# A change to a kernel

A Trainium2 kernel in raw Bass. Each change is traced through the code before it is run; then its result is given, and at the end why.

## The inputs

From the reference program:

~~~python
kernel_name = 'mk_perceiver_d1_seqx_r4_047d55'
~~~

The reference program's inputs, by name, type and shape:

~~~text
x: float32 [2, 64, 512]
ctx_2048: float32 [2, 1024, 512]
mask_BxSxS2_ff0: float32 [2, 64, 1024]
L0_xattn_wq: float32 [512, 512]
L0_xattn_bq: float32 [512]
L0_xattn_wk: float32 [512, 512]
L0_xattn_bk: float32 [512]
L0_xattn_wv: float32 [512, 512]
L0_xattn_bv: float32 [512]
L0_xattn_wo: float32 [512, 512]
L0_xattn_bo: float32 [512]
L0_attn_Wkd: float32 [128, 512]
L0_attn_bkd: float32 [128]
L0_attn_Wqd: float32 [384, 512]
L0_attn_bqd: float32 [384]
L0_attn_Wku: float32 [2048, 128]
L0_attn_bku: float32 [2048]
L0_attn_Wvu: float32 [2048, 128]
L0_attn_bvu: float32 [2048]
L0_attn_Wqu: float32 [2048, 384]
L0_attn_bqu: float32 [2048]
L0_attn_Wkr: float32 [1024, 512]
L0_attn_bkr: float32 [1024]
L0_attn_Wqr: float32 [1024, 384]
L0_attn_bqr: float32 [1024]
L0_attn_Wo: float32 [512, 2048]
L0_attn_bo: float32 [512]
L0_ffn_gate_w: float32 [16, 512]
L0_ffn_gate_b: float32 [16]
L0_ffn_w1_shared: float32 [512, 352]
L0_ffn_w2_shared: float32 [352, 512]
L0_ffn_w3_shared: float32 [512, 352]
L0_ffn_w1_routed: float32 [16, 512, 352]
L0_ffn_w2_routed: float32 [16, 352, 512]
L0_ffn_w3_routed: float32 [16, 512, 352]
~~~

## The kernel

This version passes the check below. Parts that the changes do not touch are left out, as marked.

~~~python
from contextlib import ExitStack
import concourse.bass as bass
from concourse import mybir
F32 = mybir.dt.float32
F32R = mybir.dt.float32r
BF16 = mybir.dt.bfloat16
ALU = mybir.AluOpType
ACT = mybir.ActivationFunctionType
AX = mybir.AxisListType
P = 128
B, S, D = 2, 64, 512
KEYS = 1024
KT = D // P
XH, XD = 16, 32
NPAIR = XH // 2
H, DH, DR = 16, 128, 64
DQ = 384
QT = DQ // P
HG = 4
NE, TOPK, FH = 16, 4, 352
# ... lines 21 to 23 left out
ITEM = 2048
RAW = 3
# ... lines 26 to 33 left out
def build(nc, a, out):
    ctx = ExitStack()
    with ctx:
        def sb(name, shape, dt=F32):
            return ctx.enter_context(nc.sbuf_tensor(name, shape, dt))
        def sem(name):
            return ctx.enter_context(nc.semaphore(name))
        raw = sb("raw", [P, RAW, ITEM])
# ... lines 42 to 56 left out
        qT = area[:, 9216:11264].rearrange("p (h t) -> p h t", h=H)
        kT = area[:, 11264:13312].rearrange("p (h t) -> p h t", h=H)
# ... lines 59 to 68 left out
        e13 = [halves_of(g, 0, W13) for g in range(2)]
# ... lines 70 to 73 left out
        ob = sb("ob", [P, D])
        yT = [sb("yTh", [P, KT, P], F32R), sb("yTl", [P, KT, P], F32R)]
# ... lines 76 to 101 left out
        small = sb("small", [P, 64])
        rsum = sb("rsum", [P, 32])
# ... lines 104 to 118 left out
        proj = [ctx.enter_context(nc.psum_tensor(f"proj{i}", [P, 512], F32)) for i in range(2)]
# ... lines 120 to 123 left out
        up_ps = [misc[:, :], pvp[:, :]]
        sgp = [sps[:, 0:512], sps[:, 512:1024], tps[0][:, :], tps[1][:, :]]
        ptp = [misc[:, :], pvp[:, :]]
# ... lines 127 to 133 stand in the diff
        bo_in, bd_in, bom_in, mask1_in = sem("bo_in"), sem("bd_in"), sem("bom_in"), sem("mask1_in")
# ... lines 135 to 141 stand in the diff
        xq_ready, xqT_mm, xqT_ready = sem("xq_ready"), sem("xqT_mm"), sem("xqT_ready")
        wT_mm, wT_ready = sem("wT_mm"), sem("wT_ready")
        sw_mm, sw_row, diag = sem("sw_mm"), sem("sw_row"), sem("diag_ready")
        q_mm, q_ready, qT_mm, qd_ready = sem("q_mm"), sem("q_ready"), sem("qT_mm"), sem("qd_ready")
        proj_mm, k_out, v_out = sem("proj_mm"), sem("k_out"), sem("v_out")
        s_mm, s_red, nm_ready, e_done = sem("scores_mm"), sem("scores_reduced"), sem("neg_max"), sem("exp_done")
        t_mm, pt_a, pt_d, pv_mm, o_done = sem("t_mm"), sem("pt_act"), sem("pt_dve"), sem("pv_mm"), sem("o_done")
        y_ready, yT_mm, yTh_r, yTl_r = sem("y_ready"), sem("yT_mm"), sem("yTh_ready"), sem("yTl_ready")
        down_mm, down_r, cT_mm, cTh_r, cTl_r = sem("down_mm"), sem("down_ready"), sem("cT_mm"), sem("cTh_ready"), sem("cTl_ready")
        kr_mm, krn_r, kr_roped, krT_mm, krT_r = sem("kr_mm"), sem("krn_ready"), sem("kr_roped"), sem("krT_mm"), sem("krT_ready")
        qr_mm, qr_roped, qrT_mm, qrT_r = sem("qr_mm"), sem("qr_roped"), sem("qrT_mm"), sem("qrT_ready")
        up_mm, up_out, vu_mm, vu_out = sem("up_mm"), sem("up_out"), sem("vu_mm"), sem("vu_out")
        ms_mm, mmax, mneg, me_done, mp_r = sem("mla_scores_mm"), sem("mla_max"), sem("mla_neg_max"), sem("mla_exp"), sem("mla_probs")
        qr_zero2 = sem("qr_zero_odd")
        mt_mm, mt_r, ma_mm, ma_hi, ma_lo = sem("mla_pT_mm"), sem("mla_pT"), sem("mla_attn_mm"), sem("mla_attn_hi"), sem("mla_attn_lo")
        wo_mm = sem("wo_mm")
        yT32, gate_mm, gate_e, padded = sem("yT_f32"), sem("gate_mm"), sem("gate_exp"), sem("h3_padded")
        pad_ready, tri_ready, qr_zero = sem("pad_ready"), sem("tri_ready"), sem("qr_zero")
        e13_in = [sem(f"e13_in{g}") for g in range(ERAW)]
        e2_in = [sem(f"e2_in{g}") for g in range(ERAW)]
        f_hi13, f_lo13, f_hi2, f_lo2 = sem("f_hi13"), sem("f_lo13"), sem("f_hi2"), sem("f_lo2")
        f_h1, f_h2, f_h1c, f_v, f_silu, f_h3 = sem("f_h1_mm"), sem("f_h2_mm"), sem("f_h1_copied"), sem("f_product"), sem("f_silu"), sem("f_h3")
        f_t, f_thi, f_tlo, f_out = sem("f_t_mm"), sem("f_t_hi"), sem("f_t_lo"), sem("f_out_mm")
        res_ready, out_done = sem("result_ready"), sem("out_done")
        stream = [(a["wk"], ITEM), (a["ctx"][0], ITEM), (a["wv"], ITEM)] + [(a["ctx"][c], ITEM) for c in (1, 2, 3)]
        N_X = len(stream)
        stream += [(a["wd"], ITEM)] + [(a["wkr"][j], ITEM) for j in range(2)] + [(a["wku"], ITEM)]
        stream = stream[:-1] + [(a["wqr"][j], QT * 512) for j in range(2)] + [(a["wku"], ITEM), (a["wvu"], ITEM)]
        stream += [(a["wqu"][j], QT * 512) for j in range(4)] + [(a["wom"][j], ITEM) for j in range(4)]
        place = [wk_hl, wv_hl] + ring_hl
        order = [0, 2, 1, 3, 2, 3] + [1, 2, 0, 3, 1, 2, 0, 3, 1, 2, 3, 1, 2, 3, 1]
# ... lines 173 to 178 stand in the diff
        for u in range(NPAIR):
            parts.append(("V", 2 + u // 4, u % 4))
            if u:
                parts.append(("K", 2 + (u - 1) % 2, (u - 1) // 2))
        parts.append(("K", 3, 3))
        k_before = [sum(p[0] == "K" for p in parts[:n + 1]) for n in range(len(parts))]
        v_before = [sum(p[0] == "V" for p in parts[:n + 1]) for n in range(len(parts))]
        last_k = max(n for n, p in enumerate(parts) if p[0] == "K") + 1
        last_v = max(n for n, p in enumerate(parts) if p[0] == "V") + 1
        last_c = [max(n for n, p in enumerate(parts) if p[1] == c) + 1 for c in range(4)]
        freed = [(proj_mm, n) for n in (last_k, last_c[0], last_v, last_c[1], last_c[2], last_c[3])]
# ... lines 190 to 197 left out
        def _(sp):
            def item(q):
                if q >= RAW:
                    sp.wait_ge(lo_done, q - RAW + 1)
                sp.dma_start(raw[:, q % RAW, 0:stream[q][1]], stream[q][0]).then_inc(raw_in[q % RAW], 16)
            def expert(s, w1, w3, w2):
                sp.dma_start(eraw13[s][:, 0:KT * FH], w1.rearrange("(p k) n -> p (k n)", k=KT)).then_inc(e13_in[s], 16)
                sp.dma_start(eraw13[s][:, KT * FH:W13], w3.rearrange("(p k) n -> p (k n)", k=KT)).then_inc(e13_in[s], 16)
                sp.dma_start(eraw2[s][:, 0:2 * D].rearrange("p (t n) -> p t n", t=2),
                             w2[0:2 * P, :].rearrange("(t p) n -> p t n", p=P)).then_inc(e2_in[s], 16)
                sp.dma_start(eraw2[s][0:FH - 2 * P, 2 * D:3 * D], w2[2 * P:FH, :]).then_inc(e2_in[s], 16)
            def routed(s, n):
# ... lines 210 to 221 stand in the diff
            sp.dma_start(bias_b[:, :], rows(a["bv"])).then_inc(bv_in, 16)
            item(3)
            sp.dma_start(bias_a[:, :], rows(a["bq"])).then_inc(bq_in, 16)
            sp.dma_start(wo_raw, a["wo"]).then_inc(wo_in, 16)
            item(4)
            sp.dma_start(mask[0:S, :], a["mask"][0:S, :]).then_inc(mask_in, 16)
            sp.dma_start(mask[S:P, :], a["mask"][0:S, :]).then_inc(mask_in, 16)
            item(5)
            sp.dma_start(hbias[:, :, :], a["hbias"]).then_inc(small_in, 16)
            sp.dma_start(gw[:, :, :], a["gw"]).then_inc(small_in, 16)
            sp.dma_start(gb[:, :], rows(a["gb"])).then_inc(small_in, 16)
            sp.dma_start(rope[:, :, :], a["rope"]).then_inc(small_in, 16)
            for q in range(6, 13):
                item(q)
            sp.wait_ge(pad_ready, 2)
# ... lines 237 to 240 left out
            sp.wait_ge(pad_ready, 3)
            expert(2, a["w1r"][1], a["w3r"][1], a["w2r"][1])
            sp.wait_ge(pad_ready, 4)
# ... lines 244 to 248 left out
            sp.wait_ge(res_ready, 1)
            sp.dma_start(out, x[:, :]).then_inc(out_done, 16)
            sp.wait_ge(out_done, 16)
        def rotate(nceng, eng, t, b, step, base, done):
# ... lines 253 to 255 left out
            nceng.tensor_tensor(bv[:, :, 0:half], tv[:, :, half:DR],
                                rope[:, 1:2, 0:half].to_broadcast([P, H, half]), ALU.mult).then_inc(step, 1)
            nceng.tensor_tensor(bv[:, :, half:DR], tv[:, :, 0:half],
                                rope[:, 1:2, half:DR].to_broadcast([P, H, half]), ALU.mult).then_inc(step, 1)
            eng.wait_ge(step, base + 2)
            nceng.tensor_tensor(tv, tv, rope[:, 0:1, :].to_broadcast([P, H, DR]), ALU.mult).then_inc(step, 1)
            eng.wait_ge(step, base + 3)
            nceng.tensor_tensor(t, t, b, ALU.add).then_inc(done, 1)
        @block.gpsimd
        def _(gp):
            def inverse_deviation(n):
                gp.wait_ge(stats, n + 1)
                nc.gpsimd.tensor_scalar(small[:, 60:61], mv[:, 1:2], 1e-5, None, ALU.add).then_inc(vareps, 1)
                gp.wait_ge(vareps, n + 1)
                nc.gpsimd.tensor_tensor(small[:, 61:62], small[:, 60:61], power[:, :], ALU.pow).then_inc(rstd, 1)
# ... lines 271 to 285 left out
            nc.gpsimd.memset(cmask[S:P, 0:S], NEG).then_inc(consts, 1)
# ... lines 287 to 290 left out
            gp.dma_start(mask[0:S, :], a["mask"][S:P, :]).then_inc(mask1_in, 16)
            gp.dma_start(mask[S:P, :], a["mask"][S:P, :]).then_inc(mask1_in, 16)
# ... lines 293 to 296 left out
            gp.wait_ge(pv_mm, 2 * NPAIR)
            for i in range(2):
                nc.gpsimd.memset(eraw2[i][96:P, 2 * D:3 * D], 0.0).then_inc(pad_ready, 1)
            gp.wait_ge(pad_ready, 2)
# ... lines 301 to 308 left out
            gp.wait_ge(qrn_r, 2)
            rotate(nc.gpsimd, gp, qrn, qd[:, 1024:2048], ropeq_step, 0, qr_roped)
            gp.wait_ge(qr_roped, 1)
            nc.gpsimd.memset(qd[DR:P, 1024:2048], 0.0).then_inc(qr_zero, 1)
            gp.wait_ge(qr_zero, 1)
# ... lines 314 to 328 stand in the diff
            inverse_deviation(2)
            def lo2(n, g, s):
                gp.wait_ge(f_hi2, n + 1)
                nc.gpsimd.tensor_tensor(e2[g][1], eraw2[s], e2[g][0], ALU.subtract).then_inc(f_lo2, 1)
# ... lines 333 to 340 left out
        def _(act):
            def copy(o, i):
                return nc.scalar.activation(o, i, ACT.Copy)
            def slot_free(q):
                before = [p for p in range(q) if order[p] == order[q]]
                if before:
                    act.wait_ge(*freed[before[-1]])
            def hi(q):
                w = stream[q][1]
                act.wait_ge(raw_in[q % RAW], 16 * (q // RAW + 1))
                slot_free(q)
                copy(where[q][0][:, 0:w], raw[:, q % RAW, 0:w]).then_inc(hi_done, 1)
            def k_evac(n):
                _, c, g = parts[n]
                act.wait_ge(proj_mm, n + 1)
# ... lines 356 to 366 stand in the diff
            k_evac(ks[1])
            hi(3)
            k_evac(ks[2])
            k_evac(ks[3])
            def wT_evac(dst, n):
                for k2 in range(2):
                    act.wait_ge(wT_mm, 2 * n + k2 + 1)
                    copy(dst[:, 2 * k2:2 * k2 + 2, :].rearrange("p k n -> p (k n)"), tps[k2][:, :].bitcast(BF16)).then_inc(wT_ready, 1)
            hi(4)
# ... lines 376 to 380 left out
            def exp_pair(w):
                act.wait_ge(nm_ready, w + 1)
                s = sbuf[:, w % 3, :]
                nc.scalar.activation(s, s, ACT.Exp, bias=nmax[:, 16 + w:17 + w], accum_out=rsum[:, w:w + 1]).then_inc(e_done, 1)
            def pt_evac(w):
                act.wait_ge(t_mm, 2 * w + 1)
                if w >= 2:
                    act.wait_ge(pv_mm, w - 1)
                copy(ptbuf[:, w % 2, 0:512], tps[0][:, :]).then_inc(pt_a, 1)
# ... lines 390 to 407 left out
            def yT_hi(n):
                act.wait_ge(yT_mm, n)
                copy(yT[0][:, :, :].rearrange("p k t -> p (k t)"), misc[:, :]).then_inc(yTh_r, 1)
# ... lines 411 to 413 left out
            copy(cT[0][:, :, :].rearrange("p k t -> p (k t)"), misc[:, :]).then_inc(cTh_r, 1)
            hi(11)
            hi(12)
            hi(13)
            def up_stage(n):
                act.wait_ge(up_mm, n + 1)
                if n >= 2:
                    act.wait_ge(up_t, n - 1)
                copy(stage[n % 2], up_ps[n % 2]).then_inc(up_nat, 1)
            def value_evac(j):
                act.wait_ge(vu_mm, j + 1)
                copy(vm[:, 4 * j:4 * j + 4, :].rearrange("p h d -> p (h d)"), proj[j % 2][:, :]).then_inc(vu_out, 1)
# ... lines 426 to 453 stand in the diff
                    t = pg[g][:, P * i:P * (i + 1)]
                    nc.scalar.activation(t, t, ACT.Exp, bias=mst[:, 16 + HG * g + i:17 + HG * g + i], scale=M_SCALE,
                                         accum_out=mst[:, 32 + HG * g + i:33 + HG * g + i]).then_inc(me_done, 1)
            def latent_pT(g):
                act.wait_ge(mt_mm, g + 1)
                if g >= 2:
                    act.wait_ge(ma_mm, g - 1)
                copy(ptg[g % 2], ptp[g % 2]).then_inc(mt_r, 1)
            def attn_hi(g):
                act.wait_ge(ma_mm, g + 1)
                for i in range(HG):
                    h = HG * g + i
# ... lines 466 to 481 stand in the diff
                if half == 0:
                    act.wait_ge(e13_in[s], 32 * (turn + 1))
                    if not isinstance(n, int) or n >= 2:
                        act.wait_ge(f_h2, n - 1)
                c = slice(half * KT * FH, (half + 1) * KT * FH)
                copy(e13[g][0][:, c], eraw13[s][:, c]).then_inc(f_hi13, 1)
            def hi2(n, g, s, turn):
                act.wait_ge(e2_in[s], 32 * (turn + 1))
                if not isinstance(n, int) or n >= 2:
                    act.wait_ge(f_out, n - 1)
                copy(e2[g][0], eraw2[s]).then_inc(f_hi2, 1)
# ... lines 493 to 495 left out
            def t_hi(m):
                act.wait_ge(f_t, m + 1)
                copy(hT[0].rearrange("p k t -> p (k t)"), tps[0][:, 0:FP]).then_inc(f_thi, 1)
            def h1_copy(n, g, func=ACT.Copy):
                act.wait_ge(f_h1, n + 1)
                if not isinstance(n, int) or n >= 2:
                    act.wait_ge(f_h3, n - 1)
                nc.scalar.activation(h1c[g], proj[g][:, 0:FH], func).then_inc(f_h1c, 1)
# ... lines 504 to 537 left out
        def _(v):
            count = [0]
            def link(ins):
                count[0] += 1
                ins.then_inc(dve, 1)
                v.wait_ge(dve, count[0])
# ... lines 544 to 550 stand in the diff
                v.wait_ge(proj_mm, n + 1)
                nc.vector.tensor_tensor(vbuf[c // 2][:, (c % 2) * 4 + t, :], proj[n % 2][:, :], bias_b[:, :],
                                        ALU.add).then_inc(v_out, 1)
            def layer_norm(n):
                link(nc.vector.bn_stats(st[:, 0:6], x[:, :]))
                nc.vector.bn_aggr(mv[:, :], st[:, 0:6]).then_inc(stats, 1)
                normalise(n)
            def normalise(n):
                v.wait_ge(rstd, n + 1)
                nc.vector.tensor_scalar(y[:, :], x[:, :], mv[:, 0:1], small[:, 61:62], ALU.subtract, ALU.mult).then_inc(y_ready, 1)
# ... lines 561 to 565 left out
            def quantise_rows(src, n):
                scales(src, small[:, 32:33], small[:, 33 + n:34 + n], small[:, 35:36])
                link(nc.vector.tensor_scalar(tmp[:, :], src, small[:, 35:36], QMAX, ALU.mult, ALU.min))
                link(nc.vector.tensor_scalar(tmp[:, :], tmp[:, :], -QMAX, ROUND, ALU.max, ALU.add))
                nc.vector.tensor_scalar(xq[:, :], tmp[:, :], ROUND, None, ALU.subtract).then_inc(xq_ready, 1)
            def quantise_weights(src, dst, n, loaded, done):
# ... lines 572 to 577 left out
                nc.vector.tensor_scalar(dst, src, ROUND, None, ALU.subtract).then_inc(done, 1)
            def scale_row(n):
                for t in range(4):
                    nc.vector.tensor_scalar(dg[:, t, :], ident[:, :], small[:, 16 * n + 4 + t:16 * n + 5 + t], None,
# ... lines 582 to 587 left out
                nc.vector.tensor_copy(swrow[:, :], misc[:, :]).then_inc(sw_row, 1)
            def dequantise(n):
# ... lines 590 to 601 stand in the diff
            lo(2)
            quantise_weights(wq_raw, wq_int, 0, wq_in, wq_q)
            lo(3)
            vs = [n for n, p in enumerate(parts) if p[0] == "V"]
# ... lines 606 to 608 left out
            lo(4)
# ... lines 610 to 624 left out
            for r in range(4):
                rr = slice(XD * r, XD * (r + 1))
                for b in range(B):
                    dst = qdv[rr, b, :, :].rearrange("p (g two) q -> p g two q", two=2)[:, :, r // 2, (r % 2) * S:(r % 2 + 1) * S]
                    nc.vector.tensor_scalar(dst, mv4[rr, :, b, :], X_SCALE, None, ALU.mult).then_inc(qd_ready, 1)
# ... lines 630 to 638 left out
            def pt_evac(w):
                v.wait_ge(t_mm, 2 * w + 2)
# ... lines 641 to 656 stand in the diff
            v_evac(vq.pop(0))
            for u in range(NPAIR):
# ... lines 659 to 662 left out
                    v_evac(vq.pop(0))
            pt_evac(NPAIR - 2)
# ... lines 665 to 671 stand in the diff
            nc.vector.tensor_tensor(x[:, :], x[:, :], bias_a[:, :], ALU.add).then_inc(x_bias, 1)
            for u in range(2, NPAIR):
                reduce_pair(NPAIR + u)
# ... lines 675 to 685 stand in the diff
            nc.vector.tensor_tensor(x[:, :], x[:, :], tmp[:, :], ALU.add).then_inc(x_second, 1)
            v.wait_ge(x_second, 1)
            layer_norm(1)
            def yT_lo(n):
                v.wait_ge(yTh_r, n)
                nc.vector.tensor_tensor(yT[1][:, :, :].rearrange("p k t -> p (k t)"), misc[:, :],
                                        yT[0][:, :, :].rearrange("p k t -> p (k t)"), ALU.subtract).then_inc(yTl_r, 1)
            yT_lo(1)
            v.wait_ge(down_mm, 1)
            v.wait_ge(bd_in, 16)
            nc.vector.tensor_tensor(tmp[:, :], proj[0][:, :], bias_b[:, :], ALU.add).then_inc(down_r, 1)
            lo(10)
            v.wait_ge(cTh_r, 1)
            nc.vector.tensor_tensor(cT[1][:, :, :].rearrange("p k t -> p (k t)"), misc[:, :],
                                    cT[0][:, :, :].rearrange("p k t -> p (k t)"), ALU.subtract).then_inc(cTl_r, 1)
# ... lines 701 to 706 left out
            for j in range(2):
                v.wait_ge(qr_mm, j + 1)
                nc.vector.tensor_tensor(qrn[:, 512 * j:512 * (j + 1)], sps[:, 512 * j:512 * (j + 1)],
                                        brope[:, 1024 + 512 * j:1024 + 512 * (j + 1)], ALU.add).then_inc(qrn_r, 1)
                if j == 0:
                    lo(12)
            def up_evac(n, dst, which):
                v.wait_ge(up_t, n + 1)
                j = n % 4
                nc.vector.tensor_tensor(dst[:, 4 * j:4 * j + 4, :], tps[n % 2][:, :].rearrange("p (h t) -> p h t", h=4),
                                        hbias[:, which, 4 * j:4 * j + 4].unsqueeze(2).to_broadcast([P, 4, P]),
                                        ALU.add).then_inc(up_out, 1)
            v.wait_ge(small_in, 64)
            up_evac(0, kT, 0)
# ... lines 721 to 738 stand in the diff
                for i in range(HG):
                    c = slice(P * i, P * (i + 1))
                    nc.vector.tensor_tensor_reduce(pg[g][:, c], sgp[g][:, c], cmask[:, :], 1.0, -3e38, ALU.add, ALU.max,
                                                   accum_out=mst[:, HG * g + i:HG * g + i + 1]).then_inc(mmax, 1)
                v.wait_ge(mmax, HG * (g + 1))
                nc.vector.tensor_scalar(mst[:, 16 + HG * g:16 + HG * (g + 1)], mst[:, HG * g:HG * (g + 1)], -M_SCALE, None,
                                        ALU.mult).then_inc(mneg, 1)
            def latent_norm(g):
                v.wait_ge(me_done, HG * (g + 1))
                r = mst[:, 32 + HG * g:32 + HG * (g + 1)]
                link(nc.vector.reciprocal(r, r))
                pgv = pg[g].rearrange("p (h k) -> p h k", h=HG)
                nc.vector.tensor_tensor(pgv, pgv, r.unsqueeze(2).to_broadcast([P, HG, P]), ALU.mult).then_inc(mp_r, 1)
            def attn_lo(g):
                v.wait_ge(ma_hi, HG * (g + 1))
                for i in range(HG):
                    h = HG * g + i
                    nc.vector.scalar_tensor_tensor(attnT[1][:, h, :], proj[g % 2][:, P * i:P * (i + 1)], hbias[:, 2, h:h + 1],
                                                   attnT[0][:, h, :], ALU.add, ALU.subtract).then_inc(ma_lo, 1)
            def lo13(n, g, s, half):
                v.wait_ge(f_hi13, 2 * n + 1 + half)
                c = slice(half * KT * FH, (half + 1) * KT * FH)
# ... lines 761 to 774 stand in the diff
            lo(20)
            attn_lo(3)
# ... lines 777 to 779 left out
            link(nc.vector.tensor_tensor(x[:, :], wop[:, :], x[:, :], ALU.add))
            link(nc.vector.bn_stats(st[:, 0:6], x[:, :]))
# ... lines 782 to 806 left out
            for g in range(2):
                nc.vector.memset(h3[g][:, FH:FP], 0.0).then_inc(padded, 1)
            def product(m, g, out_t, done):
                v.wait_ge(f_h1c, m + 1)
                v.wait_ge(f_h2, m + 1)
                nc.vector.tensor_tensor(out_t, h1c[g], h2p[g], ALU.mult).then_inc(done, 1)
            def weigh(m, g):
# ... lines 814 to 817 left out
                nc.vector.tensor_scalar(h3[g][:, 0:FH], vv[g], col, None, ALU.mult).then_inc(f_h3, 1)
            def t_lo(m):
                v.wait_ge(f_thi, m + 1)
                nc.vector.tensor_tensor(hT[1].rearrange("p k t -> p (k t)"), tps[0][:, 0:FP],
                                        hT[0].rearrange("p k t -> p (k t)"), ALU.subtract).then_inc(f_tlo, 1)
# ... lines 823 to 844 left out
        def _(pe):
            def mm3(o, w, m, start, stop):
# ... lines 847 to 856 stand in the diff
                if n >= 2:
                    m = n - 2
# ... lines 859 to 861 left out
                        pe.wait_ge(v_out, v_before[m])
            def part(n):
# ... lines 864 to 877 stand in the diff
                        m = split(slot, lambda t: ktile(t, k, 0, CH, CH))
                    else:
                        w = split(slot, lambda t: ktile(t, k, P * j, P * (j + 1), CH))
                        m = split(wv_hl, lambda t: ktile(t, k, 0, D, D))
                    last = mm3(proj[n % 2][:, :], w, m, k == 0, k == KT - 1)
                last.then_inc(proj_mm, 1)
            def x_transposes(n):
                pe.wait_ge(xq_ready, n + 1)
                o = misc[:, 0:256].bitcast(BF16)
                for k in range(KT):
# ... lines 888 to 937 left out
            def p_transposes(w):
                pe.wait_ge(e_done, w + 1)
# ... lines 940 to 946 left out
            def values(w):
                b, u = w // NPAIR, w % NPAIR
                if w == NPAIR:
                    pe.wait_ge(o_done, 2)
# ... lines 951 to 955 left out
                last.then_inc(pv_mm, 1)
# ... lines 957 to 985 left out
                p_transposes(w - 1)
                values(w - 2)
# ... lines 988 to 993 stand in the diff
            integer_product(woT, 1)
            def y_transposes(n):
                pe.wait_ge(y_ready, n + 1)
                yv = y[:, :].rearrange("t (p k) -> t k p", k=KT)
                for k in range(KT):
# ... lines 999 to 1010 stand in the diff
                for k in range(KT):
                    last = mm3(sps[:, 512 * j:512 * (j + 1)], split(yT, lambda t: t[:, k, :]),
                               split(where[q], lambda t: ktile(t, k, 0, D, D)), k == 0, k == KT - 1)
# ... lines 1014 to 1028 left out
            def up_transposes(n):
                pe.wait_ge(up_nat, n + 1)
                if n >= 2:
                    pe.wait_ge(up_out, n - 1)
                for t in range(4):
                    last = nc.tensor.transpose(tps[n % 2][:, P * t:P * (t + 1)], stage[n % 2][:, P * t:P * (t + 1)], ident[:, :])
                last.then_inc(up_t, 1)
# ... lines 1036 to 1053 left out
            def query_up(j):
                q = WQU_Q + j
                wait_item(q)
                pe.wait_ge(up_nat, j + 3)
                for k in range(QT):
                    last = mm3(up_ps[j % 2], split(cT, lambda t: t[:, 1 + k, :]),
                               split(where[q], lambda t: ktile(t, k, 0, 512, 512)), k == 0, k == QT - 1)
                last.then_inc(up_mm, 1)
            def rope_transposes(t4, done):
                for i in range(2):
                    for t in range(4):
                        last = nc.tensor.transpose(proj[i][:, P * t:P * (t + 1)], t4[:, 512 * i + P * t:512 * i + P * (t + 1)], ident[:, :])
                    last.then_inc(done, 1)
            query_up(0)
            pe.wait_ge(kr_roped, 1)
            pe.wait_ge(vu_out, 4)
# ... lines 1070 to 1086 stand in the diff
                    nc.tensor.matmul(o, qT[:, h, :], kT[:, h, :], start=True, stop=False)
                    last = nc.tensor.matmul(o, qrT[h % 2][:, h // 2, :], krT[:, h // 2, :], start=False, stop=True)
                last.then_inc(ms_mm, 1)
            def latent_transposes(g):
                pe.wait_ge(mp_r, g + 1)
                if g >= 2:
                    pe.wait_ge(mt_r, g - 1)
                for i in range(HG):
                    last = nc.tensor.transpose(ptp[g % 2][:, P * i:P * (i + 1)], pg[g][:, P * i:P * (i + 1)], ident[:, :])
                last.then_inc(mt_mm, 1)
            def latent_values(g):
                pe.wait_ge(mt_r, g + 1)
                if g >= 2:
                    pe.wait_ge(ma_lo, HG * (g - 1))
                for i in range(HG):
                    last = nc.tensor.matmul(proj[g % 2][:, P * i:P * (i + 1)], vm[:, HG * g + i, :], ptg[g % 2][:, P * i:P * (i + 1)],
                                            start=True, stop=True)
                last.then_inc(ma_mm, 1)
            def latent_out(g):
                q = WOM_Q + g
                wait_item(q)
                pe.wait_ge(ma_lo, HG * (g + 1))
                for i in range(HG):
                    h = HG * g + i
# ... lines 1111 to 1136 stand in the diff
                else:
                    pe.wait_ge(f_lo13, n + 1)
                if not isinstance(n, int) or n >= 2:
                    pe.wait_ge(f_h1c if half == 0 else f_h3, n - 1)
                o = proj[g][:, 0:FH] if half == 0 else h2p[g]
                base = half * KT * FH
                for k in range(KT):
                    last = mm3(o, split(yT, lambda t: t[:, k, :]),
                               split(e13[g], lambda t: t[:, base + k * FH:base + (k + 1) * FH]), k == 0, k == KT - 1)
                last.then_inc(f_h1 if half == 0 else f_h2, 1)
# ... lines 1147 to 1153 left out
            def down(m, g, start=False, stop=False):
                pe.wait_ge(f_tlo, m + 1)
                pe.wait_ge(f_lo2, m + 1)
                for t in range(FT):
                    last = mm3(pvp[:, :], split(hT, lambda s: s[:, t, :]), split(e2[g], lambda s: s[:, D * t:D * (t + 1)]),
                               start and t == 0, stop and t == FT - 1)
                last.then_inc(f_out, 1)
            def step(n, g, start=False):
                up(n, g, 0)
# ... lines 1163 to 1169 stand in the diff
            last.then_inc(gate_mm, 1)
            up(0, 0, 1)
            step(1, 1, start=True)
# ... lines 1173 to 1233 left out
~~~

## The check

Each version is built for the chip and then run in the instruction-level simulator with its race detector on. The run must end, and the outputs must be finite and agree with the reference within bounds. A version can fail by a data race, a semaphore race, a deadlock, NaN or inf, wrong values, a read of memory that it has not written, or a refusal by the build. The simulator fills memory that was never written with NaN and refuses most reads of bytes that still belong to an earlier tile.

## Change 1, to the kernel above

~~~diff
--- before.py
+++ after.py
@@ -127,7 +127,7 @@
         wop = tps[0]
         h2p = [sps[:, 0:FH], sps[:, 512:512 + FH]]
         raw_in = [sem(f"raw_in{i}") for i in range(RAW)]
-        hi_done, lo_done = sem("hi_done"), sem("lo_done")
+        hi_done, lo_done, hi_dve, lo_pool = sem("hi_done"), sem("lo_done"), sem("hi_by_dve"), sem("lo_by_pool")
         x_second, x_bias, bk_in, qrn_r, ropeq_step, f_lo13h = sem("x_second"), sem("x_bias"), sem("bk_in"), sem("qrn_ready"), sem("rope_q_step"), sem("f_lo13_half")
         x_in, wq_in, wo_in, small_in, mask_in = sem("x_in"), sem("wq_in"), sem("wo_in"), sem("small_in"), sem("mask_in")
         bq_in, bv_in, brope_in = sem("bq_in"), sem("bv_in"), sem("brope_in")
@@ -135,7 +135,7 @@
         consts = sem("consts")
         dve = sem("dve_step")
         ropek_step, up_nat, up_t = sem("rope_k_step"), sem("up_staged"), sem("up_t_mm")
-        first_in = [sem(f"first_in{i}") for i in range(2)]
+        first_in = [sem(f"first_in{i}") for i in range(2 * KT)]
         hi_first, lo_first = sem("hi_first"), sem("lo_first")
         stats, vareps, rstd = sem("ln_stats"), sem("ln_var_eps"), sem("ln_rstd")
         wq_q, wo_q = sem("wq_quantised"), sem("wo_quantised")
@@ -173,6 +173,13 @@
         where = [place[i] for i in order]
         CTX_Q = [1, 3, 4, 5]
         WD_Q, WKR_Q, WQR_Q, WKU_Q, WVU_Q, WQU_Q, WOM_Q = 6, 7, 9, 11, 12, 13, 17
+        HI_DVE, LO_POOL = WOM_Q + 2, (WOM_Q + 1, WOM_Q + 2)
+        def hi_count(q):
+            return q + 1 - (q > HI_DVE)
+        def split_at(q):
+            if q in LO_POOL:
+                return lo_pool, LO_POOL.index(q) + 1
+            return lo_done, q + 1 - sum(p < q for p in LO_POOL)
         parts = []
         for c in range(2):
             parts += [("K", c, g) for g in range(4)] + [("V", c, t) for t in range(4)]
@@ -210,12 +217,12 @@
                 sp.wait_ge(f_lo13, n - ERAW + 1)
                 sp.wait_ge(f_lo2, n - ERAW + 1)
                 expert(s, *(e_of(a[w], n - 1) for w in ("w1r", "w3r", "w2r")))
-            for h in range(2):
+            for k in range(KT):
                 for q in range(2):
-                    c = slice(h * ITEM // 2, (h + 1) * ITEM // 2)
-                    sp.dma_start(raw[:, q, c], stream[q][0][:, c]).then_inc((first_in, raw_in)[h][q], 16)
-                if h == 0:
-                    sp.dma_start(x[:, :], a["x"]).then_inc(x_in, 16)
+                    c = slice(k * D, (k + 1) * D)
+                    done = raw_in[q] if k == KT - 1 else first_in[KT * q + k]
+                    sp.dma_start(raw[:, q, c], stream[q][0][:, c]).then_inc(done, 16)
+            sp.dma_start(x[:, :], a["x"]).then_inc(x_in, 16)
             item(2)
             sp.dma_start(bkT[:, :], a["bkT"]).then_inc(bk_in, 16)
             sp.dma_start(wq_raw, a["wq"]).then_inc(wq_in, 16)
@@ -314,15 +321,20 @@
             gp.wait_ge(qrT_mm, 2)
             nc.gpsimd.memset(qrn[0:DR, :], 0.0).then_inc(qr_zero2, 1)
             gp.wait_ge(qr_zero2, 1)
+            def lo(q, made, count):
+                gp.wait_ge(made, count)
+                nc.gpsimd.tensor_tensor(where[q][1][:, :], raw[:, q % RAW, :], where[q][0][:, :], ALU.subtract).then_inc(lo_pool, 1)
+            lo(LO_POOL[0], hi_done, hi_count(LO_POOL[0]))
             gp.wait_ge(ms_mm, 4)
             nc.gpsimd.memset(eraw2[2][96:P, 2 * D:3 * D], 0.0).then_inc(pad_ready, 1)
+            lo(LO_POOL[1], hi_dve, 1)
             gp.wait_ge(ma_mm, 4)
             gp.wait_ge(pad_ready, 3)
             nc.gpsimd.memset(tri, 1.0).then_inc(tri_ready, 1)
             gp.wait_ge(tri_ready, 1)
             gp.affine_select(out=tri, in_=tri, compare_op=ALU.is_gt, fill=0.0, base=0,
                              pattern=[[1, NE], [-1, NE]], channel_multiplier=0).then_inc(tri_ready, 1)
-            gp.wait_ge(lo_done, len(stream))
+            gp.wait_ge(*split_at(len(stream) - 1))
             gp.wait_ge(tri_ready, 2)
             nc.gpsimd.memset(eraw2[3][96:P, 2 * D:3 * D], 0.0).then_inc(pad_ready, 1)
             gp.wait_ge(pad_ready, 4)
@@ -356,11 +368,11 @@
                 nc.scalar.activation(kbuf[:, g, (c % 2) * CH:(c % 2 + 1) * CH], proj[n % 2][:, :], ACT.Identity,
                                      bias=bkT[:, g:g + 1]).then_inc(k_out, 1)
             ks = [n for n, p in enumerate(parts) if p[0] == "K"]
-            for h in range(2):
+            for k in range(KT):
                 for q in range(2):
-                    c = slice(h * ITEM // 2, (h + 1) * ITEM // 2)
-                    act.wait_ge((first_in, raw_in)[h][q], 16)
-                    copy(where[q][0][:, c], raw[:, q, c]).then_inc((hi_first, hi_done)[h], 1)
+                    c = slice(k * D, (k + 1) * D)
+                    act.wait_ge(raw_in[q] if k == KT - 1 else first_in[KT * q + k], 16)
+                    copy(where[q][0][:, c], raw[:, q, c]).then_inc(hi_done if k == KT - 1 else hi_first, 1)
             hi(2)
             act.wait_ge(bk_in, 16)
             k_evac(ks[0])
@@ -426,28 +438,25 @@
             for j in range(4):
                 up_stage(j)
             value_evac(0)
+            value_evac(1)
             hi(14)
-            value_evac(1)
-            hi(15)
             value_evac(2)
             value_evac(3)
+            hi(15)
             up_stage(4)
             hi(16)
             for j in range(2):
                 act.wait_ge(krT_mm, j + 1)
                 copy(krT[:, 4 * j:4 * j + 4, :].rearrange("p j t -> p (j t)"), proj[j][:, :]).then_inc(krT_r, 1)
             up_stage(5)
-            hi(17)
-            up_stage(6)
             act.wait_ge(qrT_mm, 2)
             act.wait_ge(qr_zero, 1)
             for j in range(2):
                 for e in range(2):
                     rr = slice(DR * e, DR * (e + 1))
                     copy(qrT[e][rr, 4 * j:4 * j + 4, :].rearrange("p j t -> p (j t)"), proj[j][rr, :]).then_inc(qrT_r, 1)
-            up_stage(7)
-            hi(18)
-            hi(19)
+            up_stage(6)
+            hi(17)
             def latent_exp(g):
                 act.wait_ge(mneg, g + 1)
                 for i in range(HG):
@@ -466,16 +475,18 @@
                     nc.scalar.activation(attnT[0][:, h, :], proj[g % 2][:, P * i:P * (i + 1)], ACT.Identity,
                                          bias=hbias[:, 2, h:h + 1]).then_inc(ma_hi, 1)
             latent_exp(0)
+            up_stage(7)
+            hi(18)
+            latent_pT(0)
             latent_exp(1)
-            latent_pT(0)
+            attn_hi(0)
             latent_exp(2)
             latent_pT(1)
-            attn_hi(0)
             latent_exp(3)
             attn_hi(1)
             latent_pT(2)
+            latent_pT(3)
             attn_hi(2)
-            latent_pT(3)
             hi(20)
             attn_hi(3)
             def hi13(n, g, s, turn, half):
@@ -544,7 +555,7 @@
             def lo(q):
                 w = stream[q][1]
                 dst = where[q]
-                v.wait_ge(hi_done, q + 1)
+                v.wait_ge(hi_done, hi_count(q))
                 nc.vector.tensor_tensor(dst[1][:, 0:w], raw[:, q % RAW, 0:w], dst[0][:, 0:w], ALU.subtract).then_inc(lo_done, 1)
             def v_evac(n):
                 _, c, t = parts[n]
@@ -590,12 +601,15 @@
                 v.wait_ge(sw_row, n + 1)
                 v.wait_ge(q_mm, n + 1)
                 link(nc.vector.scalar_tensor_tensor(tmp[:, :], misc[:, :], small[:, 33 + n:34 + n], swrow[:, :], ALU.mult, ALU.mult))
-            for h in range(2):
+            for k in range(KT):
                 for q in range(2):
-                    c = slice(h * ITEM // 2, (h + 1) * ITEM // 2)
-                    v.wait_ge((hi_first, hi_done)[h], q + 1)
+                    c = slice(k * D, (k + 1) * D)
+                    if k == KT - 1:
+                        v.wait_ge(hi_done, q + 1)
+                    else:
+                        v.wait_ge(hi_first, 2 * k + q + 1)
                     nc.vector.tensor_tensor(where[q][1][:, c], raw[:, q, c], where[q][0][:, c],
-                                            ALU.subtract).then_inc((lo_first, lo_done)[h], 1)
+                                            ALU.subtract).then_inc(lo_done if k == KT - 1 else lo_first, 1)
             v.wait_ge(x_in, 16)
             layer_norm(0)
             quantise_rows(y[:, :], 0)
@@ -641,16 +655,18 @@
                 if w >= 2:
                     v.wait_ge(pv_mm, w - 1)
                 nc.vector.tensor_copy(ptbuf[:, w % 2, 512:1024], tps[1][:, :]).then_inc(pt_d, 1)
-            def attend_out(b):
-                v.wait_ge(e_done, (b + 1) * NPAIR)
-                link(nc.vector.reciprocal(rsum[:, 16 + b * NPAIR:16 + (b + 1) * NPAIR], rsum[:, b * NPAIR:(b + 1) * NPAIR]))
-                v.wait_ge(pv_mm, (b + 1) * NPAIR)
+            def attend_out(b, j0, j1):
+                c = slice(b * NPAIR + j0, b * NPAIR + j1)
+                r = slice(16 + b * NPAIR + j0, 16 + b * NPAIR + j1)
+                v.wait_ge(e_done, b * NPAIR + j1)
+                link(nc.vector.reciprocal(rsum[:, r], rsum[:, c]))
+                v.wait_ge(pv_mm, b * NPAIR + j1)
                 pv4 = pvp[:, :].rearrange("p (j two d) -> p j two d", j=NPAIR, two=2)
                 o4 = ob[:, :].rearrange("p (j two d) -> p j two d", j=NPAIR, two=2)
                 for t in range(2):
                     rr = slice(S * t, S * (t + 1))
-                    nc.vector.tensor_tensor(o4[S * b:S * (b + 1), :, t, :], pv4[rr, :, t, :],
-                                            rsum[rr, 16 + b * NPAIR:16 + (b + 1) * NPAIR].unsqueeze(2).to_broadcast([S, NPAIR, XD]),
+                    nc.vector.tensor_tensor(o4[S * b:S * (b + 1), j0:j1, t, :], pv4[rr, j0:j1, t, :],
+                                            rsum[rr, r].unsqueeze(2).to_broadcast([S, j1 - j0, XD]),
                                             ALU.mult).then_inc(o_done, 1)
             lo(5)
             vq = list(vs[8:])
@@ -665,7 +681,7 @@
             reduce_pair(NPAIR)
             pt_evac(NPAIR - 1)
             reduce_pair(NPAIR + 1)
-            attend_out(0)
+            attend_out(0, 0, NPAIR)
             pt_evac(NPAIR)
             scale_row(1)
             v.wait_ge(bo_in, 16)
@@ -675,11 +691,17 @@
                 pt_evac(NPAIR + u - 1)
                 if u in (2, 4, 6, 7):
                     lo(6 + (2, 4, 6, 7).index(u))
+            attend_out(1, 0, NPAIR - 1)
             pt_evac(2 * NPAIR - 1)
+            cut = 2 * XD * (NPAIR - 1)
+            v.wait_ge(o_done, 4)
+            link(nc.vector.tensor_reduce(small[:, 54:55], ob[:, 0:cut], AX.X, ALU.max, apply_absolute_value=True))
+            attend_out(1, NPAIR - 1, NPAIR)
+            v.wait_ge(o_done, 6)
+            link(nc.vector.tensor_reduce(small[:, 55:56], ob[:, cut:D], AX.X, ALU.max, apply_absolute_value=True))
+            link(nc.vector.tensor_reduce(small[:, 32:33], small[:, 54:56], AX.X, ALU.max))
+            quantise_rows(ob[:, :], 1)
             take_row(1)
-            attend_out(1)
-            v.wait_ge(o_done, 4)
-            quantise_rows(ob[:, :], 1)
             xqT_copy(1)
             dequantise(1)
             v.wait_ge(x_bias, 1)
@@ -721,18 +743,14 @@
             up_evac(1, kT, 0)
             lo(13)
             up_evac(2, kT, 0)
+            up_evac(3, kT, 0)
             lo(14)
-            up_evac(3, kT, 0)
             lo(15)
             v.wait_ge(bom_in, 16)
             nc.vector.tensor_tensor(x[:, :], x[:, :], bias_a[:, :], ALU.add).then_inc(x_bias, 1)
             up_evac(4, qT, 1)
             lo(16)
             up_evac(5, qT, 1)
-            lo(17)
-            up_evac(6, qT, 1)
-            lo(18)
-            up_evac(7, qT, 1)
             v.wait_ge(consts, 10)
             def latent_mask(g):
                 v.wait_ge(ms_mm, g + 1)
@@ -761,14 +779,19 @@
                 nc.vector.tensor_tensor(e13[g][1][:, c], eraw13[s][:, c], e13[g][0][:, c], ALU.subtract)\
                     .then_inc(f_lo13h if half == 0 else f_lo13, 1)
             latent_mask(0)
+            lo(17)
+            up_evac(6, qT, 1)
+            latent_norm(0)
             latent_mask(1)
-            latent_norm(0)
+            up_evac(7, qT, 1)
+            v.wait_ge(raw_in[HI_DVE % RAW], 16 * (HI_DVE // RAW + 1))
+            v.wait_ge(*freed[max(p for p in range(HI_DVE) if order[p] == order[HI_DVE])])
+            nc.vector.tensor_copy(where[HI_DVE][0][:, :], raw[:, HI_DVE % RAW, :]).then_inc(hi_dve, 1)
+            latent_mask(2)
             latent_norm(1)
-            latent_mask(2)
+            attn_lo(0)
             latent_mask(3)
-            lo(19)
             latent_norm(2)
-            attn_lo(0)
             latent_norm(3)
             attn_lo(1)
             attn_lo(2)
@@ -847,10 +870,18 @@
                 nc.tensor.matmul(o, w[0], m[0], start=start, stop=False)
                 nc.tensor.matmul(o, w[1], m[0], start=False, stop=False)
                 return nc.tensor.matmul(o, w[0], m[1], start=False, stop=stop)
+            def mm3_late_lo(o, ws, ms, turn):
+                for k, (w, m) in enumerate(zip(ws, ms)):
+                    nc.tensor.matmul(o, w[0], m[0], start=k == 0, stop=False)
+                    nc.tensor.matmul(o, w[0], m[1], start=False, stop=False)
+                pe.wait_ge(yTl_r, turn)
+                for k, (w, m) in enumerate(zip(ws, ms)):
+                    last = nc.tensor.matmul(o, w[1], m[0], start=False, stop=k == len(ws) - 1)
+                return last
             def split(hl2, f):
                 return [f(t) for t in hl2]
             def wait_item(q):
-                pe.wait_ge(lo_done, q + 1)
+                pe.wait_ge(*split_at(q))
             def ktile(t, k, lo_, hi_, n):
                 return t[:, k * n + lo_:k * n + hi_]
             def evacuated(n):
@@ -864,14 +895,14 @@
                 kind, c, j = parts[n]
                 slot = where[CTX_Q[c]]
                 evacuated(n)
-                if n == 0:
-                    pe.wait_ge(lo_first, 2)
-                else:
+                if n:
                     wait_item(CTX_Q[c])
                 if kind == "V":
                     wait_item(2)
                 for k in range(KT):
-                    if n == 0 and k == KT // 2:
+                    if n == 0 and k < KT - 1:
+                        pe.wait_ge(lo_first, 2 * (k + 1))
+                    elif n == 0:
                         wait_item(1)
                     if kind == "K":
                         w = split(wk_hl, lambda t: ktile(t, k, P * j, P * (j + 1), D))
@@ -988,6 +1019,7 @@
             row_of_scales(1)
             values(2 * NPAIR - 2)
             p_transposes(2 * NPAIR - 1)
+            pe.wait_ge(o_done, 4)
             values(2 * NPAIR - 1)
             pe.wait_ge(sw_row, 2)
             x_transposes(1)
@@ -999,12 +1031,10 @@
                     last = nc.tensor.transpose(misc[:, P * k:P * (k + 1)], yv[:, k, :], ident[:, :])
                 last.then_inc(yT_mm, 1)
             y_transposes(1)
-            pe.wait_ge(yTl_r, 1)
+            pe.wait_ge(yTh_r, 1)
             wait_item(WD_Q)
-            for k in range(KT):
-                last = mm3(proj[0][:, :], split(yT, lambda t: t[:, k, :]), split(where[WD_Q], lambda t: ktile(t, k, 0, D, D)),
-                           k == 0, k == KT - 1)
-            last.then_inc(down_mm, 1)
+            mm3_late_lo(proj[0][:, :], [split(yT, lambda t: t[:, k, :]) for k in range(KT)],
+                        [split(where[WD_Q], lambda t: ktile(t, k, 0, D, D)) for k in range(KT)], 1).then_inc(down_mm, 1)
             for j in range(2):
                 q = WKR_Q + j
                 wait_item(q)
@@ -1070,17 +1100,13 @@
             rope_transposes(krn, krT_mm)
             query_up(1)
             up_transposes(4)
-            query_up(2)
-            up_transposes(5)
             pe.wait_ge(qr_roped, 1)
             pe.wait_ge(krT_r, 2)
             rope_transposes(qrn, qrT_mm)
-            query_up(3)
-            up_transposes(6)
-            pe.wait_ge(qrT_r, 4)
-            pe.wait_ge(qr_zero2, 1)
-            pe.wait_ge(qrn_r, 2)
+            query_up(2)
+            up_transposes(5)
             def latent_scores(g):
+                pe.wait_ge(up_out, 5 + g)
                 for i in range(HG):
                     h = HG * g + i
                     o = sgp[g][:, P * i:P * (i + 1)]
@@ -1111,26 +1137,30 @@
                     last = mm3(wop[:, :], split(attnT, lambda t: t[:, h, :]), split(where[q], lambda t: ktile(t, i, 0, D, D)),
                                h == 0, h == H - 1)
                 last.then_inc(wo_mm, 1)
-            for g in range(4):
-                pe.wait_ge(up_out, 5 + g)
-                latent_scores(g)
-                if g == 0:
-                    up_transposes(7)
+            pe.wait_ge(qrT_r, 4)
+            pe.wait_ge(qr_zero2, 1)
+            pe.wait_ge(qrn_r, 2)
+            latent_scores(0)
+            query_up(3)
+            up_transposes(6)
+            latent_scores(1)
+            up_transposes(7)
             latent_transposes(0)
+            latent_scores(2)
+            latent_values(0)
+            latent_scores(3)
             latent_transposes(1)
-            latent_values(0)
+            pe.wait_ge(mmax, HG * 3)
+            latent_out(0)
             latent_values(1)
             latent_transposes(2)
-            pe.wait_ge(mmax, HG * 3)
-            latent_out(0)
+            latent_transposes(3)
             latent_values(2)
-            latent_transposes(3)
             latent_out(1)
             latent_values(3)
             latent_out(2)
             latent_out(3)
             y_transposes(2)
-            pe.wait_ge(yTl_r, 2)
             def up(n, g, half):
                 if half == 0:
                     pe.wait_ge(f_lo13h, n + 1)
@@ -1163,7 +1193,10 @@
                 h_transposes(n - 1, 1 - g)
                 up(n, g, 1)
                 down(n - 1, 1 - g, start=start)
-            up(0, 0, 0)
+            pe.wait_ge(yTh_r, 2)
+            pe.wait_ge(f_lo13h, 1)
+            mm3_late_lo(proj[0][:, 0:FH], [split(yT, lambda t: t[:, k, :]) for k in range(KT)],
+                        [split(e13[0], lambda t: t[:, k * FH:(k + 1) * FH]) for k in range(KT)], 2).then_inc(f_h1, 1)
             pe.wait_ge(yT32, 1)
             for k in range(KT):
                 last = nc.tensor.matmul(misc[:, 0:NE], tmp[:, P * k:P * (k + 1)], gw[:, k, :], start=(k == 0), stop=(k == KT - 1))
~~~

### Trace

1. Hunks in order.
- 127, 135: new semaphores `hi_dve`, `lo_pool`; `first_in` grows from 2 to 8.
- 173: `HI_DVE` = 19, `LO_POOL` = (18, 19), helpers `hi_count`, `split_at`.
- 210, 356, 590, 864: items 0 and 1 move in four column chunks of 512; `first_in`, `raw_in`, `hi_first`, `lo_first`.
- 314: GpSimd computes the low halves of items 18 and 19; its wait on `lo_done` becomes `split_at(20)`.
- 426, 466: ScalarE reordered; `hi(19)` removed.
- 544: `lo` waits `hi_count(q)`.
- 641, 665, 675: `attend_out` takes a range of pairs; batch 1 split 7 + 1; three new reduces; `take_row(1)` moves after `quantise_rows`.
- 721, 761: VectorE reordered; `lo(18)`, `lo(19)` removed; new copy for item 19.
- 847, 999, 1163: `mm3_late_lo`; `wait_item` uses `split_at`.
- 988: `pe.wait_ge(o_done, 4)` before the last `values`.
- 1070, 1111: TensorE reordered around `latent_scores`; `tps`, `misc`, `pvp`, `proj`.

2. Counts. The stream has 6 + 3 + 4 + 4 + 4 = 21 items, q = 0..20, and `order` has 21 entries. ScalarE increments `hi_done` for items 0..18 (19 counts) and item 20 (count 20); `hi_count(18)` = 19, `hi_count(20)` = 20. These agree. VectorE increments `lo_done` for items 0..17 (18 counts), then `lo(20)` gives 19. `split_at(20)` = (`lo_done`, 21 − 2 = 19), `split_at(18)` = (`lo_pool`, 1), `split_at(19)` = (`lo_pool`, 2). Every user of `split_at` is met by the right increment.

3. The sync queue does not use `split_at`: `item(q)` keeps `sp.wait_ge(lo_done, q - RAW + 1)`. Is any wait now out of reach? Item 18 waits 16 (`lo(15)`, slot 0), item 19 waits 17 (`lo(16)`, slot 1), item 20 waits 18 (`lo(17)`, slot 2). All three predecessors stay on VectorE, and 18 ≤ 19. Each refill of a `raw` slot follows the last reader of that slot.

4. First chunks. Trip k = 0: DMAs signal `first_in[0]`, `first_in[4]`; ScalarE makes `hi_first` 1, 2; VectorE waits 2·0 + q + 1 = 1, 2. Trip k = 2: `first_in[2]`, `first_in[6]`; `hi_first` 5, 6. Trip k = 3: `raw_in[0]`, `raw_in[1]` reach 16, `hi_done` 1, 2, `lo_done` 1, 2. Each DMA has its own semaphore. `part(0)` waits `lo_first` 2, 4, 6, then `lo_done` 2 for k = 3; `ktile(t, k, …, D)` reads columns 512k onward, the chunk just waited for, and with ITEM = 4·CH the context tile matches. Item 3 refills slot 0 after `lo_done` 1, the last VectorE read, which followed `hi_done` 1, the last ScalarE copy.

5. Split `attend_out`. `o_done` runs 2 (batch 0), 4 (pairs 0..6), 6 (pair 7). The first call of batch 1 waits `e_done` 15 and `pv_mm` 15, reads `rsum[:, 8:15]`, writes `rsum[:, 24:31]`. Does its read of `pvp` meet `values(15)` in the same bank? `pe.wait_ge(o_done, 4)` holds that matmul back. Does this close a cycle? `pv_mm` 15 comes from `values(14)`, which needs `pt_evac(14)`, issued in trip u = 7 before the call; `pt_evac(15)` waits `t_mm` 32, issued before the TensorE wait. No cycle there. `take_row(1)` needs only `row_of_scales(1)`, and TensorE waits `sw_row` 2 before `x_transposes(1)`. The new reduces read `ob[:, 0:448]` after `o_done` 4 and `ob[:, 448:512]` after 6. The body of `scales` is left out; it takes `small[:, 32:33]` after a linked write.

6. `mm3_late_lo`. The first pass reads `yT[0]` after `yTh_r` and both halves of the weight after `wait_item(6)`; the second reads `yT[1]` after `yTl_r`. One `start`, on the first matmul, and all twelve products are present. In the expert call, `f_lo13h` 1 covers `e13[0][1][:, 0:KT*FH]`. `proj[0]` was last read by `attn_lo(2)`, which `latent_out(2)` waited for through `ma_lo` 12.

7. The `tps` banks hold both `up_transposes` output (`tps[n % 2]`) and scores (`sgp[2]` = `tps[0]`, `sgp[3]` = `tps[1]`). `latent_scores(2)` waits `up_out` 7, which is `up_evac(6)`, the reader of `tps[0]`; `latent_scores(3)` waits 8, the reader of `tps[1]`. `latent_out(0)` writes `wop` = `tps[0]` after `mmax` 12.

8. `misc` and `pvp` serve as both `up_ps` and `ptp`. The new TensorE order is `query_up(3)` (writes `pvp`), `up_transposes(6)`, `latent_scores(1)`, `up_transposes(7)`, `latent_transposes(0)` (writes `misc`). `up_transposes(7)` waits `up_nat` 8, so both staging copies are done before either bank is rewritten. `query_up(3)` waits `up_nat` 6, the copy of `pvp` by `up_stage(5)`.

9. Does the interleaving deadlock? `latent_scores(0)` needs `up_out` 5 and `qrT_r` 4; both arrive, since `rope_transposes(qrn)` needs only `krT_r` 2 and `qr_roped`. ScalarE: `up_stage(6)`, `hi(17)`, `latent_exp(0)`. `hi(17)` fills place 3 and waits for the release of item 14, whose consumer `query_up(1)` is long issued. `hi(18)` (place 1, item 15) and the item 19 copy (place 2, item 16) wait on `query_up(2)` and `query_up(3)`; the entries of `freed` for these are left out. `query_up(3)` needs `lo(16)` and `up_nat` 6, both ahead of `latent_mask(0)`. VectorE: `up_evac(6)` needs `up_transposes(6)`, which needs `up_out` 6; `latent_mask(1)` needs `up_out` 6; `up_evac(7)` needs `up_stage(7)`, behind `latent_exp(0)`, whose `mneg` 1 is already given. `hi(20)` fills place 1 after the consumer of item 18, `latent_out(1)`: it needs `lo_pool` 1 and `ma_lo` 8. `attn_lo(1)` precedes `lo(20)`, and `attn_hi(1)` precedes `hi(20)`. Every wait has its increment ahead of it.

10. GpSimd `lo`. All operands are in SBUF. The first waits `hi_done` 19, which carries the `raw_in[0]` wait and `slot_free(18)`; the second waits `hi_dve` 1, which carries `raw_in[1]` ≥ 112 (items 1, 4, …, 19 are seven DMAs) and the release of item 16. Slots 0 and 1 are not refilled by the stream afterwards. Are `raw` slots reused behind the wait `split_at(20)`? Both GpSimd reads stand earlier on that queue; `lo(20)` follows `hi(20)`, which follows `latent_out(1)` and so `lo_pool` 1. For item 19, `lo_pool` 2 is not waited for on GpSimd before `memset(eraw2[3][96:P, …])`. The Trainium skill, GPSIMD Engine Reference, states that each core keeps to its own 16 partitions and takes instructions in turn, so partitions 96..127 are read before they are cleared. Whether `eraw2[3]` lies in `raw` is left out. The DMA behind `pad_ready` 4 waits for that memset to complete.

11. `latent_scores(0)` now runs before `qT[:, 8:16]` is written; it reads heads 0..3 only, written by `up_evac(4)`. `attn_hi(0)` and `attn_lo(0)` read `proj[0]` in turn through `ma_hi` 4, and `latent_values(2)` waits `ma_lo` 4.

12. The printed lines show matching counts, guarded banks and no cycle. The riskiest new access among them is the early read of `pvp` by `attend_out(1, 0, NPAIR - 1)`, closed by `pe.wait_ge(o_done, 4)`. What remains open rests on left-out layout: reuse of `raw` slot 1 after the GpSimd read of item 19, and any overlap of `pg` with buffers still live during `query_up(3)`. A pass is expected, with a data race as the next most likely result.

Verdict before the run: it passes the check (chance of passing: 62 in 100).

### Result

The version failed with a data race.

~~~text
RaceCondition: Serialization hazard (Pool instruction with Q7 core 6 writing SBUF partitions 96-111 then Pool instruction with Q7 core 0 writing SBUF partitions 96-111): the earlier instruction is Pool instruction #39 and engine Pool is only synchronized with Pool instructions through #38 when the current instruction issues; two Q7 cores both reading, or both writing, the same 16 SBUF partitions at the same time can corrupt data and hang the Pool engine (seen on trn2 hardware). Make the Pool engine wait for the earlier instruction's completion before it issues the current one.
Earlier instruction:
I-283 :  PL TensorTensor wait:S[hi_done]>=19 out=[dt.float32r@hl_set+10240:[[17408, 128], [1, 2048]]] in=[dt.float32@raw_set:[[6144, 128], [1, 2048]], dt.float32r@hl_set+8192:[[17408, 128], [1, 2048]]] op=AluOpType.subtract  update:S[lo_by_pool]++1
Current instruction:
I-285 :  PL Memset wait:S[mla_scores_mm]>=4 out=[dt.float32@area_set+1683712:[[17408, 32], [1, 512]]] mode=Const constant=0  update:S[pad_ready]++1
~~~

## Trying a fix

The earlier instruction, #39, is GpSimd's `lo(LO_POOL[0], ...)`: 128 partitions from 0, so Q7 core 6 writes 96-111. The current one is the memset of `eraw2[2][96:P, ...]`; its cores count from partition 96, so core 0 writes 96-111. Between them stands only the wait for `ms_mm` 4, and TensorE reaches that without `lo_pool` 1. The added `lo` set this off. The same slip recurs: the second `lo` follows that memset before the wait for `pad_ready` 3. The repair must order the first `lo` against the memset after it, and the second `lo` against the memset before it. A wait inside the helper covers what follows both calls; moving the existing `pad_ready` wait up covers the second call's predecessor.

~~~diff
--- before.py
+++ after.py
@@ -325,10 +325,11 @@
                 gp.wait_ge(made, count)
                 nc.gpsimd.tensor_tensor(where[q][1][:, :], raw[:, q % RAW, :], where[q][0][:, :], ALU.subtract).then_inc(lo_pool, 1)
+                gp.wait_ge(lo_pool, LO_POOL.index(q) + 1)
             lo(LO_POOL[0], hi_done, hi_count(LO_POOL[0]))
             gp.wait_ge(ms_mm, 4)
             nc.gpsimd.memset(eraw2[2][96:P, 2 * D:3 * D], 0.0).then_inc(pad_ready, 1)
+            gp.wait_ge(pad_ready, 3)
             lo(LO_POOL[1], hi_dve, 1)
             gp.wait_ge(ma_mm, 4)
-            gp.wait_ge(pad_ready, 3)
             nc.gpsimd.memset(tri, 1.0).then_inc(tri_ready, 1)
             gp.wait_ge(tri_ready, 1)
~~~

Each `lo` now completes before GpSimd issues its next instruction, with counts 1 and 2, and the memset behind `pad_ready` 3 completes before the second `lo`. All three waits are met by earlier instructions of the same queue, so they close no cycle. The wait for `lo_pool` 2 also orders the later memset and expert load behind the last read of `raw`. The remaining risk is a second fault later in the run, in the reordered latent stage or the first expert product. Chance of passing: 83 in 100.

The patched version passed the check.

The run confirms that the patched version passes the check; it was not run on a chip. The patch cures the fault and keeps both subtracts on GpSimd; it gives up only overlap with neighbouring Pool instructions. The moved `pad_ready` wait and the wait for `lo_pool` 2 were not tested alone. The forecast's "last read of `raw`" is wrong: `lo_pool` 2 covers item 19, while `lo(20)` also reads `raw`, covered by `lo_done` 19.

## Why change 1 failed

The deciding rule comes from the message: two Q7 cores must not both read, or both write, the same 16 partitions at once, whatever the bytes. The Trainium skill, GPSIMD Engine Reference, states that consecutive Pool instructions are no barrier between cores. In the passing kernel `gp.wait_ge(qr_zero2, 1)` had the previous Pool instruction complete before this memset. The message reports corruption and hangs seen on trn2, so a run on a chip could give wrong data or hang.

The trace in hindsight. Step 10 went wrong. It checked the waits entering each GpSimd `lo`, then passed over the neighbour of the first one, `memset(eraw2[2][96:P, …])`, and examined only the later `eraw2[3]` memset. It closed that with "each core keeps to its own 16 partitions and takes instructions in turn", which assumes a fixed mapping for an instruction that starts at partition 96, and it took only overlapping bytes to matter. That mapping is false here, since the cores are counted from the operand's start partition. The printed GpSimd code already waits on its own completions around such memsets (`qr_roped`, `qr_zero`, `qr_zero2`, `pad_ready`). The wait on `lo_pool` 2 that step 10 looked for is supplied in the patched version by the wait inside `lo`.

The counts of steps 2 to 4 hold on recount. In step 9, `up_transposes(6)` waits `up_out` 5 (`n - 1`), not 6. Its places are also wrong: `order` gives 1, 2, 3, 1 for items 17 to 20, so `hi(17)`, `hi(18)` and the item 19 copy fill places 1, 2 and 3. `hi(20)` therefore follows item 17, consumed by `latent_out(0)`, not item 18 and `latent_out(1)`, and step 10's "and so `lo_pool` 1" does not follow from it. No cycle follows from these slips. Step 12 says that what remains open rests on left-out layout; the lines that decide this fault are printed.

To carry over. When the operands of two GpSimd compute instructions start at different partitions, so that two cores can both read, or both write, the same 16 SBUF partitions, as 128 partitions from 0 and `[96:P]` do, check that GpSimd issues the later one only after a wait or an explicit drain that covers the earlier one's completion, even where the bytes are disjoint.
